# A change to a kernel

A Trainium2 kernel in Tile. Each change is traced through the code before it is run; then its result is given, and at the end why.

## The inputs

From the reference program:

~~~python
kernel_name = 'mk_gnn_ffn_d1_gnn_r16_04af3c'
~~~

The reference program's inputs, by name, type and shape:

~~~text
x: float32 [3125, 256]
src: int32 [100000]
dst: int32 [100000]
edge_type_4: int32 [100000]
L0_gnn_weights: float32 [4, 4, 256, 256]
L0_gnn_roots: float32 [4, 256, 256]
L0_gnn_biases: float32 [4, 256]
L0_gnn_ln_gamma: float32 [4, 256]
L0_gnn_ln_beta: float32 [4, 256]
L0_ffn_gamma: float32 [256]
L0_ffn_beta: float32 [256]
L0_ffn_Wr: float32 [256, 8]
L0_ffn_br: float32 [8]
L0_ffn_W1: float32 [8, 256, 512]
L0_ffn_b1: float32 [8, 512]
L0_ffn_W2: float32 [8, 512, 256]
L0_ffn_b2: float32 [8, 256]
~~~

## The kernel

This version passes the check below. Parts that the changes do not touch are left out, as marked.

~~~python
import math
from contextlib import ExitStack
import concourse.bass as bass
import concourse.tile as tile
from concourse import mybir
from concourse.bass import ds
from concourse.masks import make_identity
from concourse._compat import with_exitstack
F32 = mybir.dt.float32
F16 = mybir.dt.float16
I32 = mybir.dt.int32
U32 = mybir.dt.uint32
AF = mybir.ActivationFunctionType
ALU = mybir.AluOpType
AX = mybir.AxisListType
PSUM = bass.MemoryType.PSUM
DRAM = bass.MemoryType.DRAM
P = 128
N, D, E, R, DEPTH = 3125, 256, 100000, 4, 4
NT = (N + P - 1) // P
NROW = NT * P
NSLOT = (E + P - 1) // P
NEXP, HID = 8, 512
# ... lines 24 to 29 stand in the diff
ND = NDT * P
BW = 5
NB = (ND + BW - 1) // BW
NKEY = R * NT
def rows_of(j):
    return min(P, N - j * P)
# ... lines 36 to 43 left out
T0 = dense_slots()
NPAIR = (NSLOT - T0) // 2
def plan_blocks():
    n = []
    for b in range(NB):
# ... lines 49 to 51 left out
        first = int(E * u0 - 6 * math.sqrt(E * u0 * (1 - u0))) // P
        n.append(max(0, min(m, T0 - max(first, 0))))
    return n
BLOCKS = plan_blocks()
NQ = sum(BLOCKS)
NQG = (NQ + P - 1) // P
def plan_windows():
# ... lines 59 to 70 stand in the diff
def body(ctx, tc, x, src, dst, etype, gw, groot, gbias, ggam, gbet,
         fgam, fbet, wr, br, w1, b1, w2, b2, tile_lo, pair_v, pair_i, out):
    nc = tc.nc
    dram = ctx.enter_context(tc.tile_pool(name="dram", bufs=1, space=DRAM))
    xds = [dram.tile([NROW, D], F32, name=f"xd{i}") for i in range(DEPTH + 1)]
    tabs = [dram.tile([NROW, 2 * D], F16, name=f"tab{i}") for i in range(DEPTH)]
    const = ctx.enter_context(tc.tile_pool(name="const", bufs=1))
    ident = const.tile([P, P], F32, name="ident")
    make_identity(nc, ident)
    iota_h = const.tile([P, P], F16, name="iota_h")
    nc.gpsimd.iota(iota_h, pattern=[[1, P]], base=0, channel_multiplier=0, allow_small_or_imprecise_dtypes=True)
    one_h = const.tile([P, 1], F16, name="one_h")
    nc.vector.memset(one_h, 1.0)
    one_f = const.tile([P, P], F32, name="one_f")
# ... lines 85 to 105 stand in the diff
        nc.vector.tensor_scalar(a, a, -0.5, 1.5, op0=ALU.mult, op1=ALU.add)
        nc.vector.tensor_mul(b, y, a)
        nc.vector.tensor_scalar(z, src_ap, mv[:n, 0:1], b, op0=ALU.subtract, op1=ALU.mult)
    def put_x(pool, y, j, l):
        n = rows_of(j)
        nc.sync.dma_start(xds[l][j * P:j * P + n, :], y[:n])
        if l < DEPTH:
            hl = pool.tile([P, 2 * D], F16, tag="hl", name="hl")
            nc.scalar.activation(hl[:n, :D], y[:n], AF.Copy, scale=SCALE)
            nc.vector.scalar_tensor_tensor(hl[:n, D:], y[:n], SCALE, hl[:n, :D], op0=ALU.mult, op1=ALU.subtract)
            nc.sync.dma_start(tabs[l][j * P:j * P + n, :], hl[:n])
    def load_layer(pool, l):
        wt = pool.tile([P, 2, R + 1, D], F32, tag="wt", name="wt")
        for r in range(R):
            nc.scalar.dma_start(wt[:, :, r, :], gw[l, r].rearrange("(h p) o -> p h o", p=P))
        nc.scalar.dma_start(wt[:, :, R, :], groot[l].rearrange("(h p) o -> p h o", p=P))
        vec = pool.tile([P, 3, D], F32, tag="vec", name="vec")
# ... lines 123 to 154 stand in the diff
        nc.vector.tensor_mul(z[:n], z[:n], vec[:n, 1])
        nc.vector.tensor_add(z[:n], z[:n], vec[:n, 2])
        ex = pool.tile([P, D], F32, tag="ex", name="ex")
        nc.scalar.activation(ex[:n], z[:n], AF.Exp)
        yield
        nc.vector.scalar_tensor_tensor(z[:n], z[:n], 0.0, xt[:n], op0=ALU.max, op1=ALU.add)
        nc.vector.tensor_scalar(ex[:n], ex[:n], 1.0, -1.0, op0=ALU.min, op1=ALU.add)
        yield
        nc.vector.tensor_add(z[:n], z[:n], ex[:n])
        if l == DEPTH - 1:
            xo = pool.tile([P, D], F32, tag="xo", name="xo", bufs=1)
            nc.sync.dma_start(xo[:n], x[j * P:j * P + n, :])
# ... lines 167 to 172 stand in the diff
        for r in range(R):
            nc.tensor.matmul(pc[:n, r:r + 1], row(r, n), one_f[0:1, 0:1], start=True, stop=True)
        nc.vector.tensor_scalar(inv[:n, j, :], pc[:n, :], 1.0, scale, op0=ALU.max, op1=ALU.mult)
        nc.vector.reciprocal(inv[:n, j, :], inv[:n, j, :])
# ... lines 177 to 182 stand in the diff
                   allow_small_or_imprecise_dtypes=True)
    ki = gat.tile([P, NQG], I32, name="ki")
    pv = gat.tile([P, 3, NQG], F32, name="pv")
    with tc.tile_pool(name="prep", bufs=1) as prep, tc.tile_pool(name="pps", bufs=2, space=PSUM) as pps:
        G = NSLOT // P
# ... lines 188 to 203 left out
        st = prep.tile([P, NT, 6], F32, name="st0")
        mv = prep.tile([P, NT, 2], F32, name="mv0")
# ... lines 206 to 209 left out
        ve, y, a, b = (rs[:, i] for i in range(4))
        nc.vector.tensor_scalar(ve, mv[:, :, 1], EPS, None, op0=ALU.add)
        nc.scalar.activation(a, ve, AF.Ln)
        nc.scalar.activation(y, a, AF.Exp, scale=-0.5)
        nc.vector.tensor_mul(a, y, ve)
        nc.vector.tensor_mul(a, a, y)
        nc.vector.tensor_scalar(a, a, -0.5, 1.5, op0=ALU.mult, op1=ALU.add)
        nc.vector.tensor_mul(b, y, a)
        for j in range(NT):
# ... lines 219 to 224 stand in the diff
            rf = prep.tile([P, 7, P], F32, tag="rf", name="rf", bufs=3)
            nc.vector.tensor_copy(rf, raw)
            rfs.append(rf)
        ct = prep.tile([P, 4, 2, P], F32, name="ct")
        cb = prep.tile([P, 4, 2, P], I32, name="cb")
        nc.vector.tensor_scalar(cb[:, :, 0], raws[0][:, :4], P - 1, None, op0=ALU.bitwise_and)
        nc.vector.tensor_scalar(cb[:, :, 1], raws[0][:, :4], 7, None, op0=ALU.arith_shift_right)
# ... lines 232 to 237 left out
        padrow = prep.tile([1, 2 * P], F32, name="padrow")
        nc.vector.memset(padrow, -1.0)
        nc.sync.dma_start(ctab[T0:T0 + 1], padrow)
        for rf, col in zip(rfs, (cs_i, cd, cr)):
            for g in range(0, 7, 4):
                w = min(4, 7 - g)
                pt = pps.tile([P, 4, P], F32, tag="ptr", name="ptr")
# ... lines 245 to 250 stand in the diff
        for i, row in enumerate((P - 1, 0)):
            nc.vector.tensor_copy(sel[:, i], ident[:, row:row + 1].to_broadcast([P, P]))
        nc.sync.dma_start(pv[:, 0], pair_v)
        nc.sync.dma_start(pv[:, 1], pair_i)
        pb = pps.tile([P, 512], F32, tag="pb", name="pb")
        nc.tensor.matmul(pb[:, :T0], sel[:, 0], cd[:, :T0], start=True, stop=True)
        kq = prep.tile([P, NQG], F32, name="kq")
        for g in range(NQG):
            junk = prep.tile([P, T0], F16, tag="junk", name="junk", bufs=2)
            nc.vector.tensor_scalar(junk, pb[:, :T0], pv[:, 0, g:g + 1], 0.0, op0=ALU.is_lt, op1=ALU.add,
                                    accum_out=kq[:, g:g + 1])
        nc.vector.tensor_add(kq, kq, pv[:, 1])
        nc.vector.tensor_scalar(kq, kq, float(T0), None, op0=ALU.min)
# ... lines 264 to 268 left out
        lo = prep.tile([P, NPAIR], F32, name="lo")
# ... lines 270 to 282 left out
        nc.vector.scalar_tensor_tensor(ok, rel, float(WIN), ok, op0=ALU.is_lt, op1=ALU.mult)
# ... lines 284 to 299 left out
    big = fast.enter_context(tc.tile_pool(name="big", bufs=1))
# ... lines 301 to 305 left out
    cseg = big.tile([1, R, SEGW], F32, name="cseg")
    nc.vector.memset(cseg, 0.0)
    nc.vector.memset(xhl[:, NT - 1, :], 0.0)
    with tc.tile_pool(name="fw", bufs=2) as fw, tc.tile_pool(name="wl", bufs=1) as wl, \
            tc.tile_pool(name="gb", bufs=8) as gbp, tc.tile_pool(name="seg", bufs=2) as segp, \
            tc.tile_pool(name="fps", bufs=2, space=PSUM) as fps:
        LOOK = 3
        adds = []
        def fill_blocks():
            q = 0
            qc = None
            for b, m in enumerate(BLOCKS):
                cols = adj[:, :, b * BW:(b + 1) * BW]
                if m == 0:
                    nc.vector.memset(cols, 0.0)
                    continue
                pa = fps.tile([P, NKEY * BW], F32, tag="pd", name="pa", bufs=2)
                for i in range(m):
                    if q % P == 0:
                        g = q // P
                        qr = gbp.tile([P, 2, P], F32, tag="qr", name="qr", bufs=2)
                        nc.gpsimd.indirect_dma_start(
                            out=qr.rearrange("p a e -> p (a e)"), out_offset=None, in_=ctab[0:T0 + 1, :],
                            in_offset=bass.IndirectOffsetOnAxis(ap=ki[:, g:g + 1], axis=0))
                        nc.vector.tensor_scalar(qr[:, 1], qr[:, 1], pv[:, 2, g:g + 1], None, op0=ALU.add)
                        pt = fps.tile([P, 2, P], F32, tag="pt", name="pt", bufs=1)
                        for a in range(2):
                            nc.tensor.transpose(pt[:, a, :], qr[:, a, :], ident)
                        qc = gbp.tile([P, 2, P], F32, tag="qc", name="qc", bufs=2)
                        nc.scalar.activation(qc, pt, AF.Copy)
                    hs = gbp.tile([P, P], F16, tag="o", name="hs")
                    nc.vector.tensor_scalar(hs, iota_h, qc[:, 0, q % P:q % P + 1], None, op0=ALU.is_equal)
                    hk = gbp.tile([P, NKEY * BW], F16, tag="hk", name="hk", bufs=4)
                    nc.vector.tensor_scalar(hk, iota_b.rearrange("p k d -> p (k d)"), qc[:, 1, q % P:q % P + 1], None,
                                            op0=ALU.is_equal)
                    nc.tensor.matmul(pa, hs, hk, start=i == 0, stop=i == m - 1)
                    q += 1
                nc.scalar.activation(cols, pa.rearrange("p (k d) -> p k d", d=BW), AF.Copy, saturate=True)
                yield
        def count_dense(j):
            pc = fps.tile([P, R], F32, tag="pt", name="pc", bufs=1)
            for r in range(R):
                for s in range(NT):
                    nc.tensor.matmul(pc[:, r:r + 1], adj[:, r * NT + s, j * P:(j + 1) * P], one_h,
                                     start=s == 0, stop=s == NT - 1)
            nc.vector.tensor_copy(cntd[:, j, :], pc)
# ... lines 352 to 373 left out
        for l in range(DEPTH):
            wt, vec = load_layer(wl, l)
# ... lines 376 to 378 left out
            work = []
            held = {}
            def stage_a(q):
                g2, o2 = [], []
                for i in range(2):
# ... lines 384 to 390 stand in the diff
                    o2.append(o)
                held[q] = g2, o2
            def stage_b(q):
                g2, o2 = held.pop(q)
                pg = fps.tile([P, 3, P], F32, tag="pg", name="pg", bufs=2)
# ... lines 396 to 403 left out
                with ExitStack() as behind:
                    if len(adds) >= 4:
                        behind.enter_context(tc.issue_after(adds[-4].ins))
                    v = nc.vector.value_load(offs[0:1, q:q + 1], min_val=0, max_val=SEGW - WIN)
                d = seg[:, :, :, ds(v, WIN)]
                adds.append(nc.vector.tensor_add(d, d, pg[:, 0:2, :].rearrange("p h (r w) -> p h r w", r=R)))
                if l == 0:
# ... lines 411 to 417 stand in the diff
                for j in range(NDT):
                    if l == 0:
                        count_dense(j)
                        yield
                    keep = []
                    yield from dense_tile(j, keep)
# ... lines 424 to 426 left out
                    yield from finish(j, lambda h, r, n, o=ag: o[:, r, h, :n])
            def next_counts(j):
                if j < NDT:
                    pc = fps.tile([P, R], F32, tag="pt", name="pc", bufs=1)
                    for r in range(R):
                        nc.tensor.matmul(pc[:, r:r + 1], cseg[0:1, r, :P], one_f[0:1, 0:1], start=True, stop=True)
# ... lines 433 to 440 stand in the diff
                else:
                    yield from finish(j, lambda h, r, n: t[:, h, r, :n])
            def drain(w):
                while w:
                    for _ in w.pop(0):
# ... lines 446 to 490 left out
        for c in range(nch):
            junk = fw.tile([P, cw], F16, tag="ag", name="junk", bufs=1)
            nc.scalar.activation(junk, af[:, c * cw:(c + 1) * cw], AF.Relu, bias=neg, accum_out=mxa[:, c:c + 1])
        mxs = big.tile([P, 1], F32, name="mxs")
        nc.vector.tensor_reduce(mxs, mxa, axis=AX.X, op=ALU.add)
        nc.vector.tensor_scalar(okc[:, 3:4], mxs, 0.0, None, op0=ALU.is_equal)
        nc.vector.tensor_reduce(okc[:, 2:3], cntd, axis=AX.XY, op=ALU.add)
        pc = fps.tile([1, 4], F32, tag="pt", name="pcb", bufs=1)
        nc.tensor.matmul(pc, one_f[:, 0:1], okc, start=True, stop=True)
        want = big.tile([1, 4], F32, name="want")
        for i, v in enumerate((E - T0 * P, P, T0 * P, P)):
            nc.vector.memset(want[:, i:i + 1], float(v))
        nc.vector.tensor_tensor(want, pc, want, op=ALU.not_equal)
        wm = big.tile([1, 1], F32, name="wm")
# ... lines 505 to 599 stand in the diff
            wt, vec = load_layer(sl, l)
            for j in range(NT):
                agg = sl.tile([P, 2, R, P], F32, tag="agg", name="agg")
                nc.vector.memset(agg, 0.0)
                if l == 0:
                    cnt = sl.tile([1, R, P], F32, tag="cnt", name="cnt")
                    nc.vector.memset(cnt, 0.0)
                with tc.For_i(0, NSLOT, 1) as t:
# ... lines 608 to 613 left out
                    nc.gpsimd.indirect_dma_start(out=g, out_offset=None, in_=xds[l][0:N, :],
                                                 in_offset=bass.IndirectOffsetOnAxis(ap=ix, axis=0))
# ... lines 616 to 627 left out
                    if l == 0:
                        pn = ps.tile([1, R * P], F32, tag="pn", name="pn")
                        nc.tensor.matmul(pn, one_f[:, 0:1], o, start=True, stop=True)
                        cf = cnt.rearrange("p r w -> p (r w)")
                        nc.vector.tensor_add(cf, cf, pn)
                if l == 0:
# ... lines 634 to 639 stand in the diff
def build(shapes):
    import concourse.bacc as _bacc
    nc = _bacc.Bacc("TRN2", target_bir_lowering=False, num_devices=1)
    args = [nc.dram_tensor(n, shapes[n][0], shapes[n][1], kind="ExternalInput").ap() for n in _INS + ["tile_lo", "pair_v", "pair_i"]]
    args.append(nc.dram_tensor("out", (N, D), F32, kind="ExternalOutput").ap())
# ... lines 645 to 665 left out
~~~

## The check

Each version is built for the chip and then run in the instruction-level simulator with its race detector on. The run must end, and the outputs must be finite and agree with the reference within bounds. A version can fail by a data race, a semaphore race, a deadlock, NaN or inf, wrong values, a read of memory that it has not written, or a refusal by the build. The simulator fills memory that was never written with NaN and refuses most reads of bytes that still belong to an earlier tile. Tile gives a tile its slot at its first write; tiles of one tag take their slots in the order in which the code first writes them, while other ready work may be reordered; a deadlock over slots is found when the kernel is built. The race detector takes semaphore waits and drains, with what follows from them, as order. Queue order serves between TensorE's matmuls and transposes, except in the row-tile case below; on another engine it does not order a compute instruction's write after an earlier compute instruction's read, whatever the distance. It also counts as data races, when nothing orders them, two engines on one PSUM bank and 32-partition quadrant, reads included; two matmuls from different row tiles of one tiling mode into one bank and quadrant; and two Pool instructions in which different Q7 cores both read or both write the same 16 partitions, the cores being counted from each operand's start partition. A wait on an engine's compute instruction covers its earlier compute instructions. Most reads of SBUF or PSUM bytes last written under another tensor's name are refused, padding included.

## Change 1, to the kernel above

~~~diff
--- before.py
+++ after.py
@@ -24,6 +24,8 @@
 EPS = 1e-5
 WIN = 32
 SCALE = 64.0
+WS, XS, HS = 512.0, 16.0, 4.0
+WCOL = 4 * HID + 8 * D
 BOUND = 60000.0 / SCALE
 F8 = mybir.dt.float8e4
 NDT = 8
@@ -59,12 +61,12 @@
     tiles, hi = [], []
     for q in range(NPAIR):
         m, s = expected_dst(P * (T0 + 2 * q))
-        lo = max(0.0, math.floor(m - 6 * s - 2))
+        lo = max(0.0, math.floor(m - 5.5 * s - 1))
         tiles.append(min(NT - 1, int(lo) // P))
-        hi.append(math.ceil(m + 6 * s + 2))
+        hi.append(math.ceil(m + 5.5 * s + 1))
     width = max(h - P * t for h, t in zip(hi, tiles)) + WIN + 1
     assert width <= 2 * P
-    return tiles, 2 * P
+    return tiles, (width + 15) // 16 * 16
 TILE_OF, SEGW = plan_windows()
 OVER = SEGW - P
 @with_exitstack
@@ -85,21 +87,36 @@
     nc.vector.memset(one_f, 1.0)
     inv = const.tile([P, NT, R], F32, name="inv")
     okc = const.tile([P, 4], F32, name="okc")
+    rvec = const.tile([P, 2, D], F32, name="rvec")
+    nc.sync.dma_start(rvec[:, 0], bass.AP(tensor=fgam.tensor, offset=fgam.offset, ap=[[0, P], [1, D]]))
+    nc.sync.dma_start(rvec[:, 1], bass.AP(tensor=fbet.tensor, offset=fbet.offset, ap=[[0, P], [1, D]]))
+    wrs = const.tile([P, 2, NEXP], F32, name="wrs")
+    nc.sync.dma_start(wrs, wr.rearrange("(k p) e -> p k e", p=P))
+    brs = const.tile([P, NEXP], F32, name="brs")
+    nc.sync.dma_start(brs, bass.AP(tensor=br.tensor, offset=br.offset, ap=[[0, P], [1, NEXP]]))
+    tv = const.tile([P, NT, 8], F32, name="tv")
+    ti = const.tile([P, NT, 8], U32, name="ti")
+    nc.vector.memset(tv[:, NT - 1], 0.0)
+    nc.vector.memset(ti[:, NT - 1], NEXP)
+    xtab = dram.tile([NROW, 2 * D], F16, name="xtab")
     badi = const.tile([1, 1], I32, name="badi")
     NSC = 7 * P
-    cs_i = const.tile([P, NSC], I32, name="cs_i")
+    csr = dram.tile([P, NSC], I32, name="csr")
     cdr = dram.tile([2, P, NSC], F32, name="cdr")
     ctab = dram.tile([T0 + 1, 2 * P], F32, name="ctab")
     def row_bcast(ap, n, p=P):
         return bass.AP(tensor=ap.tensor, offset=ap.offset, ap=[[0, p], [1, n]])
-    def layernorm(pool, z, src_ap, n, tag):
+    def layernorm(pool, z, src_ap, n, tag, twice=False):
         st = pool.tile([P, 6], F32, tag=tag + "st", name=tag + "st")
         mv = pool.tile([P, 2], F32, tag=tag + "mv", name=tag + "mv")
         rs = pool.tile([P, 4], F32, tag=tag + "rs", name=tag + "rs")
         nc.vector.bn_stats(st[:n], src_ap)
         nc.vector.bn_aggr(mv[:n], st[:n])
         ve, y, a, b = (rs[:n, i:i + 1] for i in range(4))
-        nc.vector.tensor_scalar(ve, mv[:n, 1:2], EPS, None, op0=ALU.add)
+        if twice:
+            nc.vector.tensor_scalar(ve, mv[:n, 1:2], 1.0 + EPS, EPS * EPS, op0=ALU.mult, op1=ALU.add)
+        else:
+            nc.vector.tensor_scalar(ve, mv[:n, 1:2], EPS, None, op0=ALU.add)
         nc.scalar.activation(a, ve, AF.Ln)
         nc.scalar.activation(y, a, AF.Exp, scale=-0.5)
         nc.vector.tensor_scalar(a, y, ve, y, op0=ALU.mult, op1=ALU.mult)
@@ -123,32 +140,68 @@
         for i, a in enumerate((gbias, ggam, gbet)):
             nc.scalar.dma_start(vec[:, i, :], row_bcast(a[l], D))
         return wt, vec
-    def finish_tile(pool, ps, l, j, agg, wt, vec, isc):
+    def route_tile(pool, ps, x1, j):
+        n = rows_of(j)
+        xn = pool.tile([P, D], F32, tag="ex", name="xn")
+        layernorm(pool, xn[:n], x1[:n], n, "e", True)
+        yield
+        nc.vector.tensor_mul(xn[:n], xn[:n], rvec[:n, 0])
+        nc.vector.tensor_add(xn[:n], xn[:n], rvec[:n, 1])
+        yield
+        hl = pool.tile([P, 2 * D], F16, tag="hl", name="hlx")
+        nc.scalar.activation(hl[:n, :D], xn[:n], AF.Copy, scale=XS)
+        nc.vector.scalar_tensor_tensor(hl[:n, D:], xn[:n], XS, hl[:n, :D], op0=ALU.mult, op1=ALU.subtract)
+        nc.sync.dma_start(xtab[j * P:j * P + n, :], hl[:n])
+        pt = ps.tile([P, 2, P], F32, tag="pt", name="ptx", bufs=1)
+        for h in range(2):
+            nc.tensor.transpose(pt[:, h, :n], xn[:n, h * P:(h + 1) * P], ident[:n, :n])
+        xT = pool.tile([P, 2, P], F32, tag="xT", name="xTx")
+        nc.scalar.activation(xT[:, :, :n], pt[:, :, :n], AF.Copy)
+        yield
+        pl = ps.tile([P, NEXP], F32, tag="pt", name="pl", bufs=1)
+        for h in range(2):
+            nc.tensor.matmul(pl[:n], xT[:, h, :n], wrs[:, h, :], start=h == 0, stop=h == 1)
+        lg = pool.tile([P, NEXP], F32, tag="lg", name="lg")
+        nc.vector.tensor_add(lg[:n], pl[:n], brs[:n])
+        nc.vector.max(tv[:n, j], lg[:n])
+        nc.vector.max_index(ti[:n, j], tv[:n, j], lg[:n])
+        yield
+    order = {}
+    def in_order(key, ins):
+        if key in order:
+            tc.add_manual_dep(ins.ins, order[key].ins.name,
+                              mybir.DependencyInfo(mybir.DependencyClass.NoSync, mybir.DependencyReason.DATA),
+                              reason="tiles in order")
+    def finish_tile(pool, ps, l, j, agg, wt, vec, isc, chain=False):
         n = rows_of(j)
         xt = pool.tile([P, D], F32, tag="xt", name="xt")
         nc.sync.dma_start(xt[:n], xds[l][j * P:j * P + n, :])
         yield
         pt = ps.tile([P, 2, P], F32, tag="pt", name="pt", bufs=1)
         for h in range(2):
-            nc.tensor.transpose(pt[:, h, :n], xt[:n, h * P:(h + 1) * P], ident[:n, :n])
+            i = nc.tensor.transpose(pt[:, h, :n], xt[:n, h * P:(h + 1) * P], ident[:n, :n])
+            if chain:
+                in_order("x", i)
+                order["x"] = i
         xT = pool.tile([P, 2, P], F32, tag="xT", name="xT")
         nc.scalar.activation(xT[:, :, :n], pt[:, :, :n], AF.Copy)
         yield
         po = [ps.tile([P, 2, D], F32, tag="po", name="po", bufs=3) for _ in range(3)]
         for h in range(2):
-            nc.tensor.matmul(po[2][:n, 0], xT[:, h, :n], wt[:, h, R, :], start=h == 0, stop=h == 1)
-        yield
+            i = nc.tensor.matmul(po[2][:n, 0], xT[:, h, :n], wt[:, h, R, :], start=h == 0, stop=h == 1)
+            if chain:
+                in_order("w", i)
         for r in range(R):
             for h in range(2):
-                nc.tensor.matmul(po[r // 2][:n, r % 2], agg(h, r, n), wt[:, h, r, :], start=h == 0, stop=h == 1)
-            yield
+                i = nc.tensor.matmul(po[r // 2][:n, r % 2], agg(h, r, n), wt[:, h, r, :], start=h == 0, stop=h == 1)
+            if chain:
+                order["w"] = i
         acc = pool.tile([P, D], F32, tag="acc", name="acc")
         nc.vector.tensor_add(acc[:n], po[2][:n, 0], vec[:n, 0])
         for r in range(R):
             nc.vector.scalar_tensor_tensor(acc[:n], po[r // 2][:n, r % 2], isc[:n, j, r:r + 1], acc[:n],
                                            op0=ALU.mult, op1=ALU.add)
-            if r % 2:
-                yield
+        yield
         z = pool.tile([P, D], F32, tag="z", name="z")
         layernorm(pool, z[:n], acc[:n], n, "g")
         yield
@@ -167,6 +220,8 @@
             nc.vector.tensor_add(z[:n], z[:n], xo[:n])
         put_x(pool, z, j, l + 1)
         yield
+        if l == DEPTH - 1:
+            yield from route_tile(pool, ps, z, j)
     def count_rows(ps, j, row, scale):
         n = rows_of(j)
         pc = ps.tile([P, R], F32, tag="pt", name="pc", bufs=1)
@@ -177,6 +232,7 @@
     fast = ctx.enter_context(ExitStack())
     gat = fast.enter_context(tc.tile_pool(name="gat", bufs=1))
     code = gat.tile([P, NPAIR, 2], F32, name="code")
+    gsrc = gat.tile([P, NSLOT - T0], I32, name="gsrc")
     offs = gat.tile([1, NPAIR], I32, name="offs")
     iota_b = gat.tile([P, NKEY, BW], F16, name="iota_b")
     nc.gpsimd.iota(iota_b, pattern=[[1, NKEY], [NKEY, BW]], base=0, channel_multiplier=0,
@@ -219,6 +275,7 @@
             z = prep.tile([P, D], F32, tag="z0", name="z0", bufs=3)
             nc.vector.tensor_scalar(z, xall[:, j], mv[:, j, 0:1], b[:, j:j + 1], op0=ALU.subtract, op1=ALU.mult)
             put_x(prep, z, j, 0)
+        cs_i = prep.tile([P, NSC], I32, name="cs_i")
         cd = prep.tile([P, NSC], F32, name="cd")
         cr = prep.tile([P, NSC], F32, name="cr")
         for raw in raws:
@@ -245,6 +302,8 @@
                 for i in range(w):
                     nc.tensor.transpose(pt[:, i, :], rf[:, g + i, :], ident)
                 nc.vector.tensor_copy(col[:, g * P:(g + w) * P], pt[:, :w, :].rearrange("p a b -> p (a b)"))
+        nc.vector.tensor_copy(gsrc, cs_i[:, T0:NSLOT])
+        nc.sync.dma_start(csr, cs_i)
         nc.sync.dma_start(cdr[0], cd)
         nc.sync.dma_start(cdr[1], cr)
         sel = prep.tile([P, 2, P], F32, name="sel")
@@ -384,7 +443,7 @@
                     g = gbp.tile([P, 2 * D], F16, tag="g", name="g")
                     nc.gpsimd.indirect_dma_start(
                         out=g, out_offset=None, in_=tabs[l][0:N, :],
-                        in_offset=bass.IndirectOffsetOnAxis(ap=cs_i[:, T0 + 2 * q + i:T0 + 2 * q + i + 1], axis=0))
+                        in_offset=bass.IndirectOffsetOnAxis(ap=gsrc[:, 2 * q + i:2 * q + i + 1], axis=0))
                     o = gbp.tile([P, P], F16, tag="o", name="o")
                     nc.vector.tensor_scalar(o, iota_h, code[:, q, i:i + 1], None, op0=ALU.is_equal)
                     g2.append(g)
@@ -411,7 +470,7 @@
                     d = cseg[:, :, ds(v, WIN)]
                     nc.vector.tensor_add(d, d, pg[0:1, 2, :].rearrange("p (r w) -> p r w", r=R))
             def finish(j, agg):
-                return finish_tile(fw, fps, l, j, agg, wt, vec, inv)
+                return finish_tile(fw, fps, l, j, agg, wt, vec, inv, True)
             def dense_all():
                 if l == 0:
                     yield from fill_blocks()
@@ -433,8 +492,8 @@
                     nc.vector.tensor_copy(cntb, pc)
                 else:
                     count_rows(fps, j, lambda r, n: cseg[0:1, r, :n], SCALE)
-                nc.vector.tensor_copy(cseg[:, :, :P], cseg[:, :, P:2 * P])
-                nc.vector.memset(cseg[:, :, P:], 0.0)
+                nc.vector.tensor_copy(cseg[:, :, :OVER], cseg[:, :, P:])
+                nc.vector.memset(cseg[:, :, OVER:], 0.0)
             def from_seg(j, t):
                 if j < NDT:
                     nc.scalar.activation(both, t[:, :, :, :P], AF.Copy)
@@ -505,95 +564,213 @@
         nc.vector.tensor_reduce(wm, want, axis=AX.X, op=ALU.max)
         nc.vector.tensor_copy(badi, wm)
     fast.close()
+    few = ctx.enter_context(tc.tile_pool(name="few", bufs=1))
+    wall = few.tile([P, NEXP, WCOL], F16, name="wall")
+    wsq = few.tile([P, 3, NEXP], F32, name="wsq")
+    b1s = few.tile([P, NEXP, 4], F32, name="b1s")
+    b2s = few.tile([P, NEXP, D], F32, name="b2s")
+    nc.scalar.dma_start(b1s, b1.rearrange("e (k p) -> p e k", p=P))
+    for e in range(NEXP):
+        nc.scalar.dma_start(b2s[:, e], row_bcast(b2[e], D))
+    with tc.tile_pool(name="wst", bufs=3) as wst:
+        for e in range(NEXP):
+            for i, (a, c, k) in enumerate(((w1, HID, 2), (w2, D, 4))):
+                t = wst.tile([P, k, c], F32, tag="wst", name="wst")
+                (nc.sync if i else nc.scalar).dma_start(t, a[e].rearrange("(k p) h -> p k h", p=P))
+                o = wall[:, e, i * WCOL // 2:(i + 1) * WCOL // 2].rearrange("p (k s c) -> p k s c", k=k, s=2)
+                nc.scalar.activation(o[:, :, 0], t, AF.Copy, scale=WS)
+                nc.vector.scalar_tensor_tensor(o[:, :, 1], t, WS, o[:, :, 0], op0=ALU.mult, op1=ALU.subtract)
+                junk = wst.tile([P, k, c], F16, tag="wjunk", name="wjunk", bufs=1)
+                nc.scalar.activation(junk, t, AF.Square, accum_out=wsq[:, i, e:e + 1])
     flag = nc.values_load(badi[0:1, 0:1], min_val=0, max_val=1)
     with tc.If(flag > 0):
-        general(tc, x, xds, cs_i, cdr, inv, one_f, load_layer, finish_tile, count_rows)
-    with tc.tile_pool(name="few", bufs=1) as few, tc.tile_pool(name="fe", bufs=2) as fe, \
+        general(tc, x, xds, csr, cdr, inv, one_f, load_layer, finish_tile, count_rows)
+    NSL = (2 * N + NEXP * (P - 1)) // P
+    with tc.tile_pool(name="rt", bufs=1) as rt, tc.tile_pool(name="fe", bufs=2) as fe, \
             tc.tile_pool(name="feps", bufs=2, space=PSUM) as ps:
-        w1s = few.tile([P, NEXP, 2, HID], F32, name="w1s")
-        w2s = few.tile([P, NEXP, 4, D], F32, name="w2s")
-        for e in range(NEXP):
-            nc.scalar.dma_start(w1s[:, e], w1[e].rearrange("(k p) h -> p k h", p=P))
-            nc.scalar.dma_start(w2s[:, e], w2[e].rearrange("(k p) h -> p k h", p=P))
-        b1s = few.tile([P, NEXP, 4], F32, name="b1s")
-        nc.sync.dma_start(b1s, b1.rearrange("e (k p) -> p e k", p=P))
-        b2s = few.tile([NEXP, D], F32, name="b2s")
-        nc.sync.dma_start(b2s, b2)
-        wrs = few.tile([P, 2, NEXP], F32, name="wrs")
-        nc.sync.dma_start(wrs, wr.rearrange("(k p) e -> p k e", p=P))
-        brs = few.tile([P, NEXP], F32, name="brs")
-        nc.sync.dma_start(brs, row_bcast(br, NEXP))
-        gv = few.tile([P, 2, D], F32, name="gv")
-        nc.sync.dma_start(gv[:, 0], row_bcast(fgam, D))
-        nc.sync.dma_start(gv[:, 1], row_bcast(fbet, D))
-        i8 = few.tile([P, NEXP], F32, name="i8")
-        nc.gpsimd.iota(i8, pattern=[[1, NEXP]], base=0, channel_multiplier=0, allow_small_or_imprecise_dtypes=True)
+        y2 = dram.tile([2 * NROW + P, D], F32, name="y2")
+        idf = rt.tile([P, 2, NT], F32, name="idf")
+        nc.vector.tensor_copy(idf, ti.rearrange("p t e -> p e t")[:, 0:2, :])
+        i_e = rt.tile([P, NEXP, NT], F32, name="i_e")
+        nc.gpsimd.iota(i_e, pattern=[[1, NEXP], [0, NT]], base=0, channel_multiplier=0, allow_small_or_imprecise_dtypes=True)
+        i_s = rt.tile([P, NSL, NEXP], F32, name="i_s")
+        nc.gpsimd.iota(i_s, pattern=[[1, NSL], [0, NEXP]], base=0, channel_multiplier=0, allow_small_or_imprecise_dtypes=True)
+        dcode = rt.tile([P, 2, NT], F32, name="dcode")
+        nc.gpsimd.iota(dcode, pattern=[[NROW, 2], [P, NT]], base=1, channel_multiplier=1, allow_small_or_imprecise_dtypes=True)
+        prow = rt.tile([P, 1], F32, name="prow")
+        nc.gpsimd.iota(prow, pattern=[[0, 1]], base=2 * NROW + 1, channel_multiplier=1, allow_small_or_imprecise_dtypes=True)
+        iota_f = rt.tile([P, P], F32, name="iota_f2")
+        nc.gpsimd.iota(iota_f, pattern=[[1, P]], base=0, channel_multiplier=0, allow_small_or_imprecise_dtypes=True)
+        tri = rt.tile([P, P], F16, name="tri")
+        nc.gpsimd.memset(tri, 1.0)
+        nc.gpsimd.affine_select(out=tri, in_=tri, compare_op=ALU.is_gt, fill=0.0, base=0, pattern=[[1, P]], channel_multiplier=-1)
+        ones_h = rt.tile([P, P], F16, name="ones_h")
+        nc.vector.memset(ones_h, 1.0)
+        tw = rt.tile([P, 4, NT], F32, name="tw")
+        nc.vector.tensor_sub(tw[:, 0], tv[:, :, 1], tv[:, :, 0])
+        nc.scalar.activation(tw[:, 1], tw[:, 0], AF.Exp)
+        nc.vector.tensor_scalar(tw[:, 2], tw[:, 1], 1.0, None, op0=ALU.add)
+        nc.vector.reciprocal(tw[:, 2], tw[:, 2])
+        nc.vector.tensor_mul(tw[:, 3], tw[:, 1], tw[:, 2])
+        mk = rt.tile([P, 3, NEXP, NT], F16, name="mk")
+        for c in range(2):
+            nc.vector.tensor_tensor(mk[:, c], i_e, idf[:, c, None, :].to_broadcast([P, NEXP, NT]), op=ALU.is_equal)
+        nc.vector.tensor_add(mk[:, 2], mk[:, 0], mk[:, 1])
+        pp = ps.tile([P, 2, NEXP, NT], F32, tag="pt", name="pp")
+        m2 = mk[:, 2].rearrange("p e t -> p (e t)")
+        nc.tensor.matmul(pp[:, 0].rearrange("p e t -> p (e t)"), tri, m2, start=True, stop=True)
+        nc.tensor.matmul(pp[:, 1].rearrange("p e t -> p (e t)"), ones_h, m2, start=True, stop=True)
+        fl = rt.tile([P, 4, NEXP, NT], F32, name="fl")
+        nc.vector.memset(fl[:, 0], 1.0)
+        nc.vector.memset(fl[:, 0, :, 0:1], 0.0)
+        nc.vector.tensor_copy(fl[:, 1], pp[:, 1])
+        nc.vector.tensor_tensor_scan(fl[:, 2].rearrange("p e t -> p (e t)"), fl[:, 0].rearrange("p e t -> p (e t)"),
+                                     fl[:, 1].rearrange("p e t -> p (e t)"), 0.0, op0=ALU.mult, op1=ALU.add)
+        ni = rt.tile([P, NEXP], I32, name="ni")
+        nf = rt.tile([P, 4, NEXP], F32, name="nf")
+        nc.vector.tensor_scalar(nf[:, 0], fl[:, 2, :, NT - 1], float(P - 1), None, op0=ALU.add)
+        nc.vector.tensor_copy(ni, nf[:, 0])
+        nc.vector.tensor_scalar(ni, ni, 7, None, op0=ALU.arith_shift_right)
+        nc.vector.tensor_copy(nf[:, 0], ni)
+        nc.vector.memset(nf[:, 1], 1.0)
+        nc.vector.tensor_tensor_scan(nf[:, 2], nf[:, 1], nf[:, 0], 0.0, op0=ALU.mult, op1=ALU.add)
+        nc.vector.tensor_sub(nf[:, 3], nf[:, 2], nf[:, 0])
+        nc.vector.tensor_scalar(nf[:, 3], nf[:, 3], float(P), None, op0=ALU.mult)
+        pos = fl[:, 3]
+        nc.vector.tensor_sub(pos, fl[:, 2], fl[:, 1])
+        nc.vector.tensor_add(pos, pos, pp[:, 0])
+        nc.vector.tensor_add(pos, pos, nf[:, 3, :, None].to_broadcast([P, NEXP, NT]))
+        pc = rt.tile([P, 2, NT], F32, name="pc2")
+        for c in range(2):
+            nc.vector.tensor_mul(fl[:, c], mk[:, c], pos)
+            nc.vector.tensor_reduce(pc[:, c], fl[:, c].rearrange("p e t -> p t e"), axis=AX.X, op=ALU.add)
+        pi = rt.tile([P, 3, 2, NT], I32, name="pi")
+        pf = rt.tile([P, 2, 2, NT], F32, name="pf")
+        nc.vector.tensor_copy(pi[:, 0], pc)
+        nc.vector.tensor_scalar(pi[:, 1], pi[:, 0], P - 1, None, op0=ALU.bitwise_and)
+        nc.vector.tensor_scalar(pi[:, 2], pi[:, 0], 7, None, op0=ALU.arith_shift_right)
+        nc.vector.tensor_copy(pf, pi[:, 1:3])
+        se = rt.tile([1, NSL, NEXP], F32, name="se")
+        sx = rt.tile([1, NSL], F32, name="sx")
+        sxi = rt.tile([1, NSL], I32, name="sxi")
+        nc.vector.tensor_tensor(se, i_s[0:1], nf[0:1, 2, None, :].to_broadcast([1, NSL, NEXP]), op=ALU.is_ge)
+        nc.vector.tensor_reduce(sx, se, axis=AX.X, op=ALU.add)
+        nc.vector.tensor_scalar(sx, sx, float(NEXP - 1), None, op0=ALU.min)
+        nc.vector.tensor_copy(sxi, sx)
+        pvx = ps.tile([P, NSL], F32, tag="py", name="pvx")
         for j in range(NT):
             n = rows_of(j)
-            x1 = fe.tile([P, D], F32, tag="x1", name="x1")
-            nc.sync.dma_start(x1[:n], xds[DEPTH][j * P:j * P + n, :])
-            xl = fe.tile([P, D], F32, tag="xl", name="xl")
-            layernorm(fe, xl[:n], x1[:n], n, "e1")
-            xn = fe.tile([P, D], F32, tag="xn", name="xn")
-            layernorm(fe, xn[:n], xl[:n], n, "e2")
-            nc.vector.tensor_mul(xn[:n], xn[:n], gv[:n, 0])
-            nc.vector.tensor_add(xn[:n], xn[:n], gv[:n, 1])
-            pt = ps.tile([P, 2, P], F32, tag="pt", name="pt", bufs=1)
-            for h in range(2):
-                nc.tensor.transpose(pt[:, h, :n], xn[:n, h * P:(h + 1) * P], ident[:n, :n])
-            xT = fe.tile([P, 2, P], F32, tag="xT", name="xT")
-            nc.vector.tensor_copy(xT[:, :, :n], pt[:, :, :n])
-            pl = ps.tile([P, NEXP], F32, tag="pl", name="pl", bufs=1)
-            for h in range(2):
-                nc.tensor.matmul(pl[:n], xT[:, h, :n], wrs[:, h, :], start=h == 0, stop=h == 1)
-            lg = fe.tile([P, NEXP], F32, tag="lg", name="lg")
-            nc.vector.tensor_add(lg[:n], pl[:n], brs[:n])
-            tv = fe.tile([P, 8], F32, tag="tv", name="tv")
-            ti = fe.tile([P, 8], U32, tag="ti", name="ti")
-            tf = fe.tile([P, 8], F32, tag="tf", name="tf")
-            nc.vector.max(tv[:n], lg[:n])
-            nc.vector.max_index(ti[:n], tv[:n], lg[:n])
-            nc.vector.tensor_copy(tf[:n], ti[:n])
-            dw = fe.tile([P, 4], F32, tag="dw", name="dw")
-            nc.vector.tensor_sub(dw[:n, 0:1], tv[:n, 1:2], tv[:n, 0:1])
-            nc.scalar.activation(dw[:n, 1:2], dw[:n, 0:1], AF.Exp)
-            nc.vector.tensor_scalar(dw[:n, 2:3], dw[:n, 1:2], 1.0, None, op0=ALU.add)
-            nc.vector.reciprocal(dw[:n, 2:3], dw[:n, 2:3])
-            nc.vector.tensor_mul(dw[:n, 3:4], dw[:n, 1:2], dw[:n, 2:3])
-            wf = fe.tile([P, 2, NEXP], F32, tag="wf", name="wf")
-            nc.vector.tensor_scalar(wf[:n, 0], i8[:n], tf[:n, 0:1], dw[:n, 2:3], op0=ALU.is_equal, op1=ALU.mult)
-            nc.vector.tensor_scalar(wf[:n, 1], i8[:n], tf[:n, 1:2], dw[:n, 3:4], op0=ALU.is_equal, op1=ALU.mult)
-            nc.vector.tensor_add(wf[:n, 0], wf[:n, 0], wf[:n, 1])
-            pw = ps.tile([NEXP, P], F32, tag="pl", name="pw", bufs=1)
-            nc.tensor.transpose(pw[:, :n], wf[:n, 0], ident[:n, :n])
-            wT = fe.tile([NEXP, P], F32, tag="wT", name="wT")
-            nc.vector.tensor_copy(wT[:, :n], pw[:, :n])
-            py = ps.tile([P, D], F32, tag="py", name="py", bufs=2)
-            nc.tensor.matmul(py[:n], wT[:, :n], b2s, start=True, stop=True)
+            for c in range(2):
+                oh = fe.tile([P, P], F32, tag="oh", name="oh", bufs=4)
+                nc.vector.tensor_scalar(oh[:n], iota_f[:n], pf[:n, 0, c, j:j + 1], None, op0=ALU.is_equal)
+                ov = fe.tile([P, NSL], F32, tag="ov", name="ov", bufs=4)
+                nc.vector.tensor_scalar(ov[:n], i_s[:n, :, 0], pf[:n, 1, c, j:j + 1], dcode[:n, c, j:j + 1],
+                                        op0=ALU.is_equal, op1=ALU.mult)
+                nc.tensor.matmul(pvx, oh[:n], ov[:n], start=j + c == 0, stop=j == NT - 1 and c == 1)
+        tk = rt.tile([P, 3, NSL], F32, name="tk")
+        tki = rt.tile([P, 2, NSL], I32, name="tki")
+        nc.vector.tensor_scalar(tk[:, 0], pvx, 0.0, prow, op0=ALU.is_equal, op1=ALU.mult)
+        nc.vector.scalar_tensor_tensor(tk[:, 0], pvx, -1.0, tk[:, 0], op0=ALU.add, op1=ALU.add)
+        nc.vector.tensor_copy(tki[:, 1], tk[:, 0])
+        nc.vector.tensor_scalar(tk[:, 1], pvx, -1.0, 0.0, op0=ALU.add, op1=ALU.max)
+        nc.vector.tensor_scalar(tk[:, 2], tk[:, 1], float(NROW), float(-NROW), op0=ALU.is_ge, op1=ALU.mult)
+        nc.vector.tensor_add(tk[:, 1], tk[:, 1], tk[:, 2])
+        nc.vector.tensor_copy(tki[:, 0], tk[:, 1])
+        ident_h = rt.tile([P, P], F16, name="ident_h")
+        nc.vector.tensor_copy(ident_h, ident)
+        scat = []
+        for s in range(NSL):
+            xg = fe.tile([P, 2, 2, P], F16, tag="xg", name="xg", bufs=4)
+            nc.gpsimd.indirect_dma_start(out=xg.rearrange("p a h f -> p (a h f)"), out_offset=None, in_=xtab[0:N, :],
+                                         in_offset=bass.IndirectOffsetOnAxis(ap=tki[:, 0, s:s + 1], axis=0))
+            e = nc.vector.value_load(sxi[0:1, s:s + 1], min_val=0, max_val=NEXP - 1)
+            ws = fe.tile([P, WCOL], F16, tag="ws", name="ws")
+            nc.vector.tensor_copy(ws, wall[:, ds(e, 1), :].rearrange("p o c -> p (o c)"))
+            bs = fe.tile([P, 4], F32, tag="bs", name="bs")
+            nc.vector.tensor_copy(bs, b1s[:, ds(e, 1), :].rearrange("p o c -> p (o c)"))
+            w1v = ws[:, :WCOL // 2].rearrange("p (k s c) -> p k s c", k=2, s=2)
+            w2v = ws[:, WCOL // 2:].rearrange("p (k s c) -> p k s c", k=4, s=2)
+            px = ps.tile([P, 2, 2, P], F16, tag="pt", name="px")
+            for a in range(2):
+                for h in range(2):
+                    nc.tensor.transpose(px[:, a, h], xg[:, a, h], ident_h)
+            xT = fe.tile([P, 2, 2, P], F16, tag="xTh", name="xTh")
+            nc.scalar.activation(xT, px, AF.Copy)
+            ph = ps.tile([P, 4, P], F32, tag="ph", name="ph")
+            hf = fe.tile([P, 4, P], F32, tag="hf", name="hf")
+            for k in range(4):
+                for h in range(2):
+                    for i, (a, b) in enumerate(((0, 0), (0, 1), (1, 0))):
+                        nc.tensor.matmul(ph[:, k], w1v[:, h, a, k * P:(k + 1) * P], xT[:, b, h],
+                                         start=h + i == 0, stop=h + i == 3)
+                nc.scalar.activation(hf[:, k], ph[:, k], AF.Gelu, bias=bs[:, k:k + 1], scale=1.0 / (WS * XS))
+            hh = fe.tile([P, 2, 4, P], F16, tag="hh", name="hh")
+            nc.scalar.activation(hh[:, 0], hf, AF.Copy, scale=HS)
+            nc.vector.scalar_tensor_tensor(hh[:, 1], hf, HS, hh[:, 0], op0=ALU.mult, op1=ALU.subtract)
+            py = ps.tile([P, D], F32, tag="py", name="py")
+            for k in range(4):
+                for i, (a, b) in enumerate(((0, 0), (0, 1), (1, 0))):
+                    nc.tensor.matmul(py, hh[:, a, k], w2v[:, k, b], start=k + i == 0, stop=k + i == 5)
+            ys = fe.tile([P, D], F32, tag="ys", name="ys", bufs=3)
+            nc.vector.scalar_tensor_tensor(ys, py, 1.0 / (WS * HS), b2s[:, ds(e, 1), :].rearrange("p o c -> p (o c)"),
+                                           op0=ALU.mult, op1=ALU.add)
+            st = nc.gpsimd.indirect_dma_start(out=y2, out_offset=bass.IndirectOffsetOnAxis(ap=tki[:, 1, s:s + 1], axis=0),
+                                              in_=ys, in_offset=None)
+            tc.declare_no_dep(st.ins, group="y2", reason="other rows")
+            tc.add_to_no_dep_group("y2", st.ins)
+            scat.append(st)
+        fence = nc.vector.memset(rt.tile([1, 1], F32, name="fence"), 0.0)
+        for st in scat:
+            tc.add_manual_dep(fence.ins, st.ins.name, mybir.DependencyInfo(mybir.DependencyClass.Sync, mybir.DependencyReason.DATA),
+                              reason="all rows are there")
+        def after_all(load):
+            tc.add_manual_dep(load.ins, fence.ins.name, mybir.DependencyInfo(mybir.DependencyClass.Sync, mybir.DependencyReason.DATA),
+                              reason="all rows are there")
+        for j in range(NT):
+            n = rows_of(j)
+            yt = fe.tile([P, 3, D], F32, tag="yt", name="yt", bufs=4)
+            nc.sync.dma_start(yt[:n, 0], xds[DEPTH][j * P:j * P + n, :])
+            after_all(nc.scalar.dma_start(yt[:n, 1], y2[j * P:j * P + n, :]))
+            after_all(nc.sync.dma_start(yt[:n, 2], y2[NROW + j * P:NROW + j * P + n, :]))
             o = fe.tile([P, D], F32, tag="o", name="o")
-            nc.vector.tensor_add(o[:n], x1[:n], py[:n])
-            for e in range(NEXP):
-                ph = ps.tile([P, 4, P], F32, tag="ph", name="ph", bufs=2)
-                for k in range(4):
-                    for h in range(2):
-                        nc.tensor.matmul(ph[:, k, :n], w1s[:, e, h, k * P:(k + 1) * P], xT[:, h, :n],
-                                         start=h == 0, stop=h == 1)
-                hs = fe.tile([P, 4, P], F32, tag="hs", name="hs")
-                for k in range(4):
-                    nc.scalar.activation(hs[:, k, :n], ph[:, k, :n], AF.Gelu, bias=b1s[:, e, k:k + 1])
-                py = ps.tile([P, D], F32, tag="py", name="py", bufs=2)
-                for k in range(4):
-                    nc.tensor.matmul(py[:n], hs[:, k, :n], w2s[:, e, k, :], start=k == 0, stop=k == 3)
-                nc.vector.scalar_tensor_tensor(o[:n], py[:n], wf[:n, 0, e:e + 1], o[:n], op0=ALU.mult, op1=ALU.add)
-            nc.sync.dma_start(out[j * P:j * P + n, :], o[:n])
-def general(tc, x, xds, cs_i, cdr, inv, one_f, load_layer, finish_tile, count_rows):
+            nc.vector.scalar_tensor_tensor(o[:n], yt[:n, 1], tw[:n, 2, j:j + 1], yt[:n, 0], op0=ALU.mult, op1=ALU.add)
+            nc.vector.scalar_tensor_tensor(o[:n], yt[:n, 2], tw[:n, 3, j:j + 1], o[:n], op0=ALU.mult, op1=ALU.add)
+            nc.scalar.dma_start(out[j * P:j * P + n, :], o[:n])
+        fq = rt.tile([P, 3], F32, name="fq")
+        nc.vector.tensor_reduce(fq[:, 0:2], wsq[:, 0:2], axis=AX.X, op=ALU.add)
+        nc.vector.tensor_mul(fl[:, 0, :, 0:4], b1s, b1s)
+        nc.vector.tensor_reduce(fq[:, 2:3], fl[:, 0, :, 0:4], axis=AX.XY, op=ALU.add)
+        pq = ps.tile([1, 3], F32, tag="pt", name="pq")
+        nc.tensor.matmul(pq, one_f[:, 0:1], fq, start=True, stop=True)
+        fb = rt.tile([1, 8], F32, name="fb")
+        ga = rt.tile([1, 2, D], F32, name="ga")
+        nc.vector.scalar_tensor_tensor(ga, rvec[0:1, 0:2], -1.0, rvec[0:1, 0:2], op0=ALU.mult, op1=ALU.max)
+        nc.vector.tensor_reduce(fb[:, 0:2], ga, axis=AX.X, op=ALU.max)
+        nc.vector.tensor_scalar(fb[:, 2:3], fb[:, 0:1], fb[:, 1:2], 16.0, op0=ALU.add, op1=ALU.mult)
+        nc.vector.tensor_mul(fb[:, 3:4], fb[:, 2:3], fb[:, 2:3])
+        nc.vector.tensor_scalar(fb[:, 3:4], fb[:, 3:4], pq[:, 0:1], None, op0=ALU.mult)
+        nc.vector.tensor_scalar(fb[:, 4:5], fb[:, 3:4], 1.9e8, None, op0=ALU.is_lt)
+        nc.vector.tensor_scalar(fb[:, 5:6], fb[:, 2:3], 3700.0, None, op0=ALU.is_lt)
+        nc.vector.tensor_scalar(fb[:, 6:7], pq[:, 0:1], 14400.0, None, op0=ALU.is_lt)
+        nc.vector.tensor_scalar(fb[:, 7:8], pq[:, 1:2], 14400.0, None, op0=ALU.is_lt)
+        fr = rt.tile([1, 2], F32, name="fr")
+        nc.vector.tensor_reduce(fr[:, 0:1], fb[:, 4:8], axis=AX.X, op=ALU.add)
+        nc.vector.tensor_scalar(fr[:, 1:2], pq[:, 2:3], 250000.0, None, op0=ALU.is_lt)
+        nc.vector.tensor_add(fr[:, 0:1], fr[:, 0:1], fr[:, 1:2])
+        nc.vector.tensor_scalar(badi, fr[:, 0:1], 5.0, None, op0=ALU.not_equal)
+    flag = nc.values_load(badi[0:1, 0:1], min_val=0, max_val=1)
+    with tc.If(flag > 0):
+        general_experts(tc, xds[DEPTH], rvec, tv, ti, ident, w1, b1, w2, b2, layernorm, out)
+def general(tc, x, xds, csr, cdr, inv, one_f, load_layer, finish_tile, count_rows):
     nc = tc.nc
     with tc.tile_pool(name="sl", bufs=1) as sl, tc.tile_pool(name="sw", bufs=2) as sw, \
             tc.tile_pool(name="sps", bufs=1, space=PSUM) as ps:
         iota_f = sl.tile([P, R * P], F32, name="iota_f")
         nc.gpsimd.iota(iota_f, pattern=[[1, R * P]], base=0, channel_multiplier=0, allow_small_or_imprecise_dtypes=True)
-        cd = sl.tile([P, cs_i.shape[1]], F32, name="cd")
-        cr = sl.tile([P, cs_i.shape[1]], F32, name="cr")
+        cs_i = sl.tile([P, csr.shape[1]], I32, name="cs_i")
+        cd = sl.tile([P, csr.shape[1]], F32, name="cd")
+        cr = sl.tile([P, csr.shape[1]], F32, name="cr")
+        nc.sync.dma_start(cs_i, csr)
         nc.sync.dma_start(cd, cdr[0])
         nc.sync.dma_start(cr, cdr[1])
         for l in range(DEPTH):
@@ -634,6 +811,66 @@
                     count_rows(ps, j, lambda r, n: cnt[0:1, r, :n], 1.0)
                 for _ in finish_tile(sw, ps, l, j, lambda h, r, n: agg[:, h, r, :n], wt, vec, inv):
                     pass
+def general_experts(tc, x1d, rvec, tv, ti, ident, w1, b1, w2, b2, layernorm, out):
+    nc = tc.nc
+    with tc.tile_pool(name="gew", bufs=1) as gw, tc.tile_pool(name="ge", bufs=2) as ge, \
+            tc.tile_pool(name="geps", bufs=2, space=PSUM) as ps:
+        i8 = gw.tile([P, NEXP], F32, name="i8")
+        nc.gpsimd.iota(i8, pattern=[[1, NEXP]], base=0, channel_multiplier=0, allow_small_or_imprecise_dtypes=True)
+        b1s = gw.tile([P, NEXP, 4], F32, name="b1g")
+        nc.sync.dma_start(b1s, b1.rearrange("e (k p) -> p e k", p=P))
+        for e in range(NEXP):
+            w1s = gw.tile([P, 2, HID], F32, tag="w1s", name="w1s")
+            w2s = gw.tile([P, 4, D], F32, tag="w2s", name="w2s")
+            b2s = gw.tile([P, D], F32, tag="b2s", name="b2g")
+            nc.sync.dma_start(w1s, w1[e].rearrange("(k p) h -> p k h", p=P))
+            nc.sync.dma_start(w2s, w2[e].rearrange("(k p) h -> p k h", p=P))
+            nc.sync.dma_start(b2s, bass.AP(tensor=b2.tensor, offset=b2.offset + e * D, ap=[[0, P], [1, D]]))
+            for j in range(NT):
+                n = rows_of(j)
+                x1 = ge.tile([P, D], F32, tag="x1", name="x1")
+                nc.sync.dma_start(x1[:n], x1d[j * P:j * P + n, :])
+                xn = ge.tile([P, D], F32, tag="xn", name="xn")
+                layernorm(ge, xn[:n], x1[:n], n, "e1", True)
+                nc.vector.tensor_mul(xn[:n], xn[:n], rvec[:n, 0])
+                nc.vector.tensor_add(xn[:n], xn[:n], rvec[:n, 1])
+                pt = ps.tile([P, 2, P], F32, tag="pt", name="pt")
+                for h in range(2):
+                    nc.tensor.transpose(pt[:, h, :n], xn[:n, h * P:(h + 1) * P], ident[:n, :n])
+                xT = ge.tile([P, 2, P], F32, tag="xT", name="xT")
+                nc.vector.tensor_copy(xT[:, :, :n], pt[:, :, :n])
+                tf = ge.tile([P, 2], F32, tag="tf", name="tf")
+                nc.vector.tensor_copy(tf[:n], ti[:n, j, 0:2])
+                dw = ge.tile([P, 4], F32, tag="dw", name="dw")
+                nc.vector.tensor_sub(dw[:n, 0:1], tv[:n, j, 1:2], tv[:n, j, 0:1])
+                nc.scalar.activation(dw[:n, 1:2], dw[:n, 0:1], AF.Exp)
+                nc.vector.tensor_scalar(dw[:n, 2:3], dw[:n, 1:2], 1.0, None, op0=ALU.add)
+                nc.vector.reciprocal(dw[:n, 2:3], dw[:n, 2:3])
+                nc.vector.tensor_mul(dw[:n, 3:4], dw[:n, 1:2], dw[:n, 2:3])
+                wf = ge.tile([P, 2, NEXP], F32, tag="wf", name="wf")
+                for c in range(2):
+                    nc.vector.tensor_scalar(wf[:n, c], i8[:n], tf[:n, c:c + 1], dw[:n, 2 + c:3 + c],
+                                            op0=ALU.is_equal, op1=ALU.mult)
+                nc.vector.tensor_add(wf[:n, 0], wf[:n, 0], wf[:n, 1])
+                ph = ps.tile([P, 4, P], F32, tag="ph", name="ph")
+                hs = ge.tile([P, 4, P], F32, tag="hs", name="hs")
+                for k in range(4):
+                    for h in range(2):
+                        nc.tensor.matmul(ph[:, k, :n], w1s[:, h, k * P:(k + 1) * P], xT[:, h, :n],
+                                         start=h == 0, stop=h == 1)
+                    nc.scalar.activation(hs[:, k, :n], ph[:, k, :n], AF.Gelu, bias=b1s[:, e, k:k + 1])
+                py = ps.tile([P, D], F32, tag="py", name="py")
+                for k in range(4):
+                    nc.tensor.matmul(py[:n], hs[:, k, :n], w2s[:, k, :], start=k == 0, stop=k == 3)
+                y = ge.tile([P, D], F32, tag="y", name="y")
+                nc.vector.tensor_add(y[:n], py[:n], b2s[:n])
+                o = ge.tile([P, D], F32, tag="o", name="o")
+                if e:
+                    nc.sync.dma_start(o[:n], out[j * P:j * P + n, :])
+                else:
+                    nc.vector.tensor_copy(o[:n], x1[:n])
+                nc.vector.scalar_tensor_tensor(o[:n], y[:n], wf[:n, 0, e:e + 1], o[:n], op0=ALU.mult, op1=ALU.add)
+                nc.sync.dma_start(out[j * P:j * P + n, :], o[:n])
 _INS = ["x", "src", "dst", "edge_type_4", "L0_gnn_weights", "L0_gnn_roots", "L0_gnn_biases", "L0_gnn_ln_gamma",
         "L0_gnn_ln_beta", "L0_ffn_gamma", "L0_ffn_beta", "L0_ffn_Wr", "L0_ffn_br", "L0_ffn_W1", "L0_ffn_b1",
         "L0_ffn_W2", "L0_ffn_b2"]
~~~

### Trace

1. Diff in order.
- Constants WS, XS, HS, WCOL = 4096.
- `plan_windows`: 5.5 sigma, SEGW rounded up to 16.
- const: rvec, wrs, brs, tv, ti. DRAM: xtab, csr. `cs_i` moves to prep.
- `layernorm(twice)`, `route_tile`, `in_order`; `finish_tile` loses some yields.
- gsrc replaces `cs_i` in the gathers; cseg's carry moves OVER columns.
- Pool few holds fp16 split weights, made from tiles staged in wst.
- Tail: slots of 128 tokens per expert, gather from xtab, scatter to y2, fence, combine, bounds check, `general_experts`.

2. Window carry. `cseg[:, :, :OVER] <- cseg[:, :, P:]` moves SEGW-128 columns, and `assert width <= 2 * P` gives OVER <= 128. Source starts at 128, so the ranges never overlap; the memset covers OVER to SEGW. Other uses of OVER stand in left-out lines.

3. gsrc. Written by `tensor_copy(gsrc, cs_i[:, T0:NSLOT])` after the transposes fill `cs_i`; NSLOT = 782 <= NSC = 896. The gather column `2*q+i` reaches at most 2*NPAIR-1, inside the tile. The fallback reads `csr` back from DRAM.

4. Do the NoSync edges in `in_order` form a cycle? Each points at an instruction traced earlier. The three po tiles (bufs=3) are written without a yield and then read by acc, so in the order of the code one `finish_tile` first writes all three before another does, and each slot is released after acc's last read of it. "pt" has one slot: ptx is read by xT before pl is first written. No cycle appears in the printed lines. The driver of `work` is left out. PSUM: pd 2 + pt 1 + pg 2 + po 3 = 8 banks, as before.

5. `route_tile`. Two layernorms collapse to rstd = 1/sqrt(v(1+eps)+eps²); the tensor_scalar computes exactly that argument. For j = 24, n = 3125-3072 = 53; tv and ti of that tile are preset to 0.0 and 8 before the 53-row write, so every row read later is written. `hlx` has put_x's hl shape, and put_x does not make hl at l+1 = DEPTH.

6. Weights. wall is 8*4096*2 = 64 KiB, b2s 8 KiB, wst 3*4 KiB plus 2 KiB junk: well inside a partition once fast is closed. Views (k s c) are 2*2*512 and 4*2*256 = 2048 each. Tail PSUM: pt, py and ph with two slots each, 6 banks.

7. Slot counts. `tri` keeps column > partition, so pp[:,0] is an exclusive prefix; the scan resets at t = 0 of every expert. nf[2] is the inclusive slot count and nf[3] the exclusive one times 128. Masked sums give pc. Rows 53 up in the last tile have id 8, so their masks are zero and the loop reads only [:n].

8. Slot to token. ov carries dcode = 1 + c*3200 + 128j + p; the one-hot product places it in pvx, and an empty place gives 0. Empty source: max(-1,0) = 0, a written xtab row. Empty destination: -1 + prow = 2*NROW + p. Filled: code-1, minus NROW for the source if it is >= NROW. Each y2 row that the combine reads has one writer.

9. Expert matmuls. Group ph[:,k]: start only at (h,i) = (0,0), stop only at (1,2); py: start at (0,0), stop at (3,2). Group k closes before group k+1 starts in that bank, so clearing written-bits costs nothing. The transposes have fp16 input, identity and output. Scales cancel: 1/(WS*XS), 1/(WS*HS).

10. Scatter order. `tc.declare_no_dep(st.ins, group="y2", reason="other rows")` removes the edges between scatters. Are the rows always different? Real rows are. The destination of an empty place is 2*NROW + p for every slot s, so two slots empty at one p write the same 1 KiB.

11. Do such slots stand close together? NSL = (6250+1016)//128 = 56. With a partial last slot in each expert, about half empty, the used slots number about 6250/128 + 4 = 52.8. Slots such as 53, 54 and 55 would then be wholly empty, and all write rows 6400 to 6527; slot 52, the last expert's partial one, writes some of them. The exact number depends on the routing.

12. What else could order scatter 54 after 53? ys has bufs=3: the ys of slot 56 would wait for scatter 53, so the nearest ordered pair is s and s+3. xg has bufs=4 and belongs to the gather. tki is only read. The fence waits come after all scatters. Both scatters are issued from gpsimd; the Trainium skill's DMA page states that two DMAs through one engine and queue are not ordered and only the completion semaphore orders them. No such wait lies between 53 and 54. For partial slots seven apart, such as 6 and 13, the ys chain closes the case.

13. Does this harm values? The pad rows are never loaded: loads stop at rows NROW+3125. The result stays correct; the overlap is still two unordered DRAM writes. Whether the no-dependency group also silences the detector is not shown.

14. Combine: each y2 load gets a Sync edge from fence, and fence from all 56 scatters, so the reads are ordered.

15. Bounds check: badi is rewritten after its earlier load by a tracked access; fl[:,0,:,0:4] is [P,8,4], matching b1s. pq as a PSUM pointer scalar is read by VectorE, which may read PSUM. `general_experts` needs 6 banks.

16. Weighing: the remaining places close on printed lines. The one claim the code contradicts is "other rows": trailing empty slots share the 128 pad rows with no wait for neighbours. The forecast is a data race on y2, short of certain because it depends on the routing and on how indirect writes are watched.

Verdict before the run: it fails with a data race (chance of passing: 44 in 100).

### Result

The version failed with a data race.

~~~text
RaceCondition: Single-core race (core 0)
WRITE(y2_57426) without proper synchronization with prior op WRITE(y2_57426) that updates DMASW2_49 to 3200, but this WRITE only waited on DMASW2_49 >= 3184. Both are SDMA packets (numbered per (queue, engine) ring, over the whole run, in the order their producers registered them): prior is packet #1490 on SWDGE queue 0 (qPoolDynamic) engine 0; current is packet #1491 on SWDGE queue 0 (qPoolDynamic) engine 0: same ring (engine 0), but no packet from #1490 up to (not including) #1491 carries DMB or WB, and a bit on the later packet itself orders nothing before it. Remedy: DMB or WB on the earli [cut]
Prior Instruction I-61654 :  PL DMACopy wait:S[DVE_49]>=10270 out=[dt.float32@y2_57426_set:[[256, 6528], [1, 256]]] in=[dt.float32@ys_61650_set:[[256, 128], [1, 256]], dt.int32@tki_57745_set+107:[[112, 128], [1, 1]], R[Pool_last_index_61652]] queue=qPoolDynamic mode=Copy oob_is_err=True cce_op=AluOpType.bypass single_packet=False ant_dge_precooked=False  update:S[DMASW2_49]+=16
Current Instruction I-61729 :  PL DMACopy wait:S[DVE_49]>=10282 out=[dt.float32@y2_57426_set:[[256, 6528], [1, 256]]] in=[dt.float32@ys_61725_set:[[256, 128], [1, 256]], dt.int32@tki_57745_set+108:[[112, 128], [1, 1]], R[Pool_last_index_61727]] queue=qPoolDynamic mode=Copy oob_is_err=True cce_op=AluOpType.bypass single_packet=False ant_dge_precooked=False  update:S[DMASW3_49]+=16
~~~

## Trying a fix

Steps 10 to 12 found it. `tki` offsets 107 (prior) and 108 (current) are `tki[:, 1]` columns 51 and 52; both scatters write pad rows, unordered by `DMASW2_49 >= 3184`. The remedy is cut. Repair: pad rows per slot, making "other rows" true.

~~~diff
--- before.py
+++ after.py
@@ -589,5 +589,5 @@
     with tc.tile_pool(name="rt", bufs=1) as rt, tc.tile_pool(name="fe", bufs=2) as fe, \
             tc.tile_pool(name="feps", bufs=2, space=PSUM) as ps:
-        y2 = dram.tile([2 * NROW + P, D], F32, name="y2")
+        y2 = dram.tile([2 * NROW + NSL * P, D], F32, name="y2")
         idf = rt.tile([P, 2, NT], F32, name="idf")
         nc.vector.tensor_copy(idf, ti.rearrange("p t e -> p e t")[:, 0:2, :])
@@ -598,6 +598,6 @@
         dcode = rt.tile([P, 2, NT], F32, name="dcode")
         nc.gpsimd.iota(dcode, pattern=[[NROW, 2], [P, NT]], base=1, channel_multiplier=1, allow_small_or_imprecise_dtypes=True)
-        prow = rt.tile([P, 1], F32, name="prow")
-        nc.gpsimd.iota(prow, pattern=[[0, 1]], base=2 * NROW + 1, channel_multiplier=1, allow_small_or_imprecise_dtypes=True)
+        prow = rt.tile([P, NSL], F32, name="prow")
+        nc.gpsimd.iota(prow, pattern=[[P, NSL]], base=2 * NROW + 1, channel_multiplier=1, allow_small_or_imprecise_dtypes=True)
         iota_f = rt.tile([P, P], F32, name="iota_f2")
         nc.gpsimd.iota(iota_f, pattern=[[1, P]], base=0, channel_multiplier=0, allow_small_or_imprecise_dtypes=True)
@@ -670,5 +670,5 @@
         tk = rt.tile([P, 3, NSL], F32, name="tk")
         tki = rt.tile([P, 2, NSL], I32, name="tki")
-        nc.vector.tensor_scalar(tk[:, 0], pvx, 0.0, prow, op0=ALU.is_equal, op1=ALU.mult)
+        nc.vector.scalar_tensor_tensor(tk[:, 0], pvx, 0.0, prow, op0=ALU.is_equal, op1=ALU.mult)
         nc.vector.scalar_tensor_tensor(tk[:, 0], pvx, -1.0, tk[:, 0], op0=ALU.add, op1=ALU.add)
         nc.vector.tensor_copy(tki[:, 1], tk[:, 0])
~~~

An empty place p of slot s now goes to row 2*NROW + 128*s + p, so no two scatters share a row. The largest is 6400 + 7167 = 13567, inside the 13568 rows and exact in fp32. `prow` takes 224 bytes per partition; VectorE still reads one PSUM tensor, `pvx`. The combine loads keep their rows. What remains is a fault in the fence, combine or bounds check, which the first message may have hidden. Chance of passing: 85 in 100.

The patched version passed the check.

The run confirms the cause: with a pad row of its own for every place of every slot, no race is reported. It does not exercise a chip, where the patched version was not run. The patch cures the fault, adds no order and keeps the scatters free to overlap; it gives up DRAM, since `y2` grows from 6528 to 13568 rows. The printed code shows no other scatter to mend.

## Why change 1 failed

The rule comes from the message and the Trainium skill's DMA page: packets of one ring start in order, but their writes are not ordered, and nothing is ordered across engines. So two scatters that are declared independent, and that no wait or buffer reuse orders, need destinations that differ in every row, padding included. Before the change nothing needed this protection: the tail had no `y2` and no scatter, and each tile stored its own rows of `out` by a plain DMA.

On a chip the writes would be unordered too, but the combine loads only rows below 6325, so the output would be unharmed (not run).

The trace in hindsight. The forecast was right, by the right cause: steps 10 to 12 decided it. Step 12 slips in its example, "the ys of slot 56 would wait for scatter 53": slots run 0 to 55, so that slot does not exist; the last such wait is that of slot 55 for scatter 52. Its spacing of s and s+3 stands. Step 11's "53, 54 and 55" was a guess from half-full partial slots; the pair reported is 51 and 52. Step 13's open doubt is settled: the no-dependency group does not silence the detector. Step 16 says too much in "the remaining places close on printed lines": step 4 left the driver of `work` unseen, and step 2 the other uses of OVER. The pass of the patched version gives no sign of trouble there.

To carry over. When scatters are declared independent because they write other rows, work out the destination of padding entries too, across neighbouring scatters that no buffer reuse orders.
